# A change to a kernel

A Trainium2 kernel in raw Bass for eight cores. Each change is traced through the code before it is run; then its result is given, and at the end why.

## The inputs

From the reference program:

~~~python
kernel_name = 'mk_xattn_ffn_d1_seqx_r4_cef4a8'
~~~

The reference program's inputs, by name, type and shape, before any split over the cores:

~~~text
x: float32 [16, 256, 512]
ctx_2048: float32 [16, 256, 512]
L0_xattn_Wq: float32 [256, 256]
L0_xattn_bq: float32 [256]
L0_xattn_Wk: float32 [256, 256]
L0_xattn_bk: float32 [256]
L0_xattn_Wv: float32 [256, 256]
L0_xattn_bv: float32 [256]
L0_xattn_Wo: float32 [256, 256]
L0_xattn_bo: float32 [256]
L0_ffn_A: float32 [8, 64, 512]
L0_ffn_B: float32 [8, 512, 64]
L0_ffn_Wr: float32 [8, 512]
L0_ffn_br: float32 [8]
~~~

## The kernel

This version passes the check below. Parts that the changes do not touch are left out, as marked.

~~~python
from contextlib import ExitStack
import concourse.bass as bass
from concourse import mybir
F32 = mybir.dt.float32
F32R = mybir.dt.float32r
ALU = mybir.AluOpType
ACT = mybir.ActivationFunctionType
X_AXIS = mybir.AxisListType.X
P = 128
CORES = 8
ALL_BATCHES, C, T = 16, 256, 512
BATCHES = ALL_BATCHES // CORES
HEADS, KC = 16, 16
SCALE = float(KC) ** -0.5
E, R, D = 8, 64, 512
EPS = 1e-5
CH = C // P
DCH = D // P
QUADS = HEADS // 4
PIECES = T // P
STEPS = QUADS * PIECES
LAG = 6
UNITS = 4 * STEPS
S1_BANKS = 3
S2_BANKS = 3
TURN_EVERY = UNITS // QUADS
WARM_UPS = 3
WARM_ROWS, WARM_HIDDEN = 6, 3
PAIRS = HEADS // 2
HALF = P // 2
PARTS = 3
SPARE = 3
NORM = 14
QUAD_NORM = [0, 3, 7, 10]
ROUTE = 10
BLOCKS = T // 32
V_ROW = 3 * (KC + 1) + 32
BANK_TURNS = {
    "side": [("q1", 0), ("k1", 1), ("v0", 1), ("v1", 1), ("out0", 0), ("out1", 0), ("x_turn0", 0), ("x_turn1", 0),
             ("hidden0", 0), ("hidden_turn1", 0), ("y1", 0)],
# ... lines 41 to 47 left out
PROJECTIONS = [["k0", "q0", "k1", "q1"], ["k0", "k1", "q0", "q1"]]
STEPS_ALL = BATCHES * STEPS
PE_AT = {
# ... lines 51 to 57 left out
ACT_AT = {
    "value_first": (1, 0), "k0": (2, 2), "xn": [(1, 1), (1, 2)], "k1": (3, 2), "q0": (4, 3), "q1": (5, 2),
    "split_router": (5, 3), "value_second": [(7, 4), (14, 0)], "split_a": [(9, 0), (10, 0)],
    "split_b": [(20, 1), (21, 1)], "x_turn": [(29, 0), (30, 0)], "logits": (32, 1), "logit_exp": (32, 3),
    "hidden_turn": [(34, 0), (35, 0)],
}
DVE_AT = {
    "residual": [(25, 2), (27, 0)], "statistics2": [(25, 3), (27, 1)], "aggregate2": [(26, 1), (27, 3)],
    "x_turn": [(29, 1), (30, 1)], "route_start": (32, 1), "route_choice": (32, 2), "gate": (32, 3),
    "gate_hidden": [(33, 0), (34, 0)], "hidden_turn": [(34, 1), (35, 1)], "result0": (38, 0),
    "turn": [(4 * n + 10, 1) for n in range(BATCHES * QUADS - 1)],
    "normalise": [(11, 1), (15, 1), (19, 1), (23, 1), (27, 2), (31, 1), (35, 1)],
    "turn_back": {(16, 3): 1, (24, 1): 3, (33, 0): 5},
}
def s1_slot(unit):
    return unit + max(0, (unit - 2) // TURN_EVERY)
def turn_slot(n):
    return TURN_EVERY * (n + 1) + 2 + n
LAST_STEPS = STEPS_ALL + 1
LAST_UNITS = 4 * (LAST_STEPS - LAG)
def s2_places():
    places, free, last = [], [], {}
    for unit in range(BATCHES * UNITS):
        bank = unit % S2_BANKS if unit < LAST_UNITS else (unit - LAST_UNITS) % (S2_BANKS + 1)
        places.append(bank)
        free.append(last.get(bank))
        last[bank] = unit
    return places, free
S2_PLACE, S2_FREE = s2_places()
def stand_alone(eng, sem):
    eng.sem_inc(sem, 1)
def xattn_experts(nc, x, ctx_in, wq_t, wk_t, wv_t, wo_t, bq, bk, bv, bo, a_t, b_t, wr_t, br, out):
    with ExitStack() as stack:
        def sb(name, shape, dt=F32):
            return stack.enter_context(nc.sbuf_tensor(name, shape, dt))
        def bank(name):
            return stack.enter_context(nc.psum_tensor(name, [P, 512], F32))
        def sem(name):
            return stack.enter_context(nc.semaphore(name))
        def split(name, shape):
            return sb(f"{name}_hi", shape, F32R), sb(f"{name}_lo", shape, F32R)
# ... lines 99 to 126 left out
        max_rows = sb("max_rows", [4 * PIECES, 2, P], F32R)
        probs = sb("probs", [P, 2, 4, T])
        v_plain = sb("v_plain", [P, PIECES, C])
        v_ones = sb("v_ones", [P, QUADS, PIECES, V_ROW])
        turned = sb("turned", [P, BLOCKS, 32])
        inv_sum = sb("inv_sum", [P, BLOCKS, 1])
        normed = sb("normed", [P, BLOCKS, 32])
        heads = [sb(f"heads{c}", [P, T]) for c in range(CH)]
        x2 = [part[:, :, :].bitcast(F32) for part in (q_hi, k_hi)]
        xn2 = hidden = sb("row_tiles", [P, CH, T])
# ... lines 137 to 163 left out
        pv_bank = bank("pv_bank")
# ... lines 165 to 180 left out
        ident_set = sem("ident_set")
        passed = sem("passed")
# ... lines 183 to 195 left out
        exp_done = sem("exp_done")
        pv_done = sem("pv_done")
        norm_done = sem("norm_done")
        qk_ready = sem("qk_ready")
        qk_hi_done = sem("qk_hi_done")
        qk_raw_done = sem("qk_raw_done")
        qk_lo_done = sem("qk_lo_done")
# ... lines 203 to 208 left out
        out_ready = sem("out_ready")
# ... lines 210 to 230 left out
        xn2_done = sem("xn2_done")
        route_done = sem("route_done")
        exp_logit_done = sem("exp_logit_done")
        def quad_v(q):
            return v_ones[:, q, :, 0:4 * (KC + 1)].rearrange("p s (i k) -> p s i k", k=KC + 1)
        x_view = x.rearrange("b (c p) t -> b p c t", p=P)
        ctx_view = ctx_in.rearrange("b (c p) t -> b p c t", p=P)
        out_view = out.rearrange("b (c p) t -> b p c t", p=P)
        a_raw, b_raw = [ctx[0], xn[0]], [ctx[1], xn[1]]
        later_loads = [(wo[:, :, :], wo_t), (bo_sb[:, :], bo), (wr_raw[:, :, :], wr_t), (br_sb[:, :], br)]
        def projected(name, batch):
            return batch * 4 + PROJECTIONS[batch].index(name) + 1
        block = stack.enter_context(nc.Block())
        @block.sync
        def _(sp):
            def load_x(b):
                for c in range(CH):
                    sp.dma_start(xn[b][:, c, :], x_view[b, :, c, :]).then_inc(x_in[b][c], 16)
            def load_ctx(b):
                sp.dma_start(ctx[b][:, :, :], ctx_view[b, :, :, :]).then_inc(ctx_in_sem[b], 16)
# ... lines 251 to 265 left out
            def stack_max(n):
                b, q = n // QUADS, n % QUADS
                for m, done in enumerate((max_hi_done, max_lo_done)):
                    sp.wait_ge(done, n + 1)
                    to = q_stack[b][SPARE + 32 * m:P:HALF, 2 * q:2 * q + 2, :]
                    sp.dma_start(to.bitcast(F32), max_rows[:, m, :].bitcast(F32)).then_inc(max_rows_in[q], 16)
            def store(b, t):
                sp.wait_ge(y_done, b * 2 + (t + 1))
                stand_alone(sp, passed)
                sp.dma_start(out_view[b, :, t, :], y_out[:, t, :]).then_inc(out_stored[t], 16)
            def load_bias(to, bias, done):
                for side, half in enumerate(bias.rearrange("(m a) c -> a m c", a=2)[a] for a in range(2)):
                    sp.dma_start(to[HALF * side:HALF * side + HALF, :], half).then_inc(done, 16)
            load_x(0)
            load_ctx(0)
            sp.dma_start(wk_raw[:, :, :], wk_t).then_inc(first_weights_in[0], 16)
            sp.dma_start(wq_raw[:, :, :], wq_t).then_inc(first_weights_in[1], 16)
            load_bias(bk_sb, bk, bk_in)
            load_bias(bq_sb, bq, bq_in)
            sp.dma_start(wv[:, :, :], wv_t).then_inc(first_weights_in[2], 16)
            load_x(1)
            sp.dma_start(bv_sb[:, :], bv.partition_broadcast(P)).then_inc(bv_in, 16)
            def load_later_weights():
                for to, src in later_loads:
                    sp.dma_start(to, src).then_inc(later_weights_in, 16)
                sp.wait_ge(qk_ready, projected("q1", 0))
                sp.wait_ge(v_ready, 2)
                for half in range(2):
                    sp.dma_start(a_raw[half][:, :, :], a_t[:, 2 * half:2 * half + 2, :]).then_inc(a_in, 16)
            def load_b():
                sp.wait_ge(qk_ready, projected("q1", 1))
                sp.wait_ge(v_ready, 4)
                for half in range(2):
                    sp.dma_start(b_raw[half][:, :, :], b_t[:, 2 * half:2 * half + 2, :]).then_inc(b_in, 16)
            def load_x_again(b):
                for c in range(CH):
                    sp.wait_ge(stack_in[c], 2 * 96)
                sp.dma_start(x2[b], x_view[b, :, :, :]).then_inc(x_again_in[b], 16)
            stack_chunk(0, 0)
            load_ctx(1)
# ... lines 306 to 310 left out
            stack_max(1)
            for b in range(BATCHES):
                load_x_again(b)
            stack_max(2)
            load_b()
            for n in range(3, BATCHES * QUADS):
                stack_max(n)
            for b in range(BATCHES):
                for t in range(CH):
                    store(b, t)
            for t in range(CH):
                sp.wait_ge(out_stored[t], 16 * BATCHES)
        @block.gpsimd
        def _(pool):
            nc.gpsimd.memset(ident[:, :], 0.0).then_inc(ident_set, 1)
            nc.gpsimd.memset(v_ones[:, :, :, :], 0.0).then_inc(ident_set, 1)
            for e in range(E):
                last = nc.gpsimd.memset(rank[:, :, e:e + 1], float(E - e))
            last.then_inc(ident_set, 1)
            nc.gpsimd.memset(minus_half[:, :], -0.5).then_inc(ident_set, 1)
            pool.wait_ge(ident_set, 4)
            nc.gpsimd.affine_select(out=ident[:, :], in_=ident[:, :], compare_op=ALU.not_equal, fill=1.0, base=0,
                                    pattern=[[-1, P]], channel_multiplier=1).then_inc(ident_set, 1)
            for q in range(QUADS):
                last = nc.gpsimd.memset(quad_v(q)[:, :, :, KC:KC + 1], 1.0)
            last.then_inc(ident_set, 1)
            pool.wait_ge(ident_set, 6)
            def bias_v(b, q):
                pool.wait_ge(v_plain_done, b * 2 + 2)
                if b == 0 and q == 0:
                    pool.wait_ge(bv_in, 16)
                if b * STEPS + (4 * q + 4 - STEPS) > 0:
                    pool.wait_ge(pv_done, b * STEPS + (4 * q + 4 - STEPS))
                stand_alone(pool, passed)
                bias = bv_sb[:, 64 * q:64 * q + 64].rearrange("p (i k) -> p i k", k=KC)
                nc.gpsimd.tensor_tensor(
                    quad_v(q)[:, :, :, 0:KC], v_plain[:, :, 64 * q:64 * q + 64].rearrange("p s (i k) -> p s i k", k=KC),
                    bias.unsqueeze(1).to_broadcast([P, PIECES, 4, KC]), ALU.add).then_inc(v_ones_done, 1)
            def second_low(n):
                name = PROJECTIONS[1][n]
                hi, lo, c = *{"k": (k_hi, k_lo), "q": (q_hi, q_lo)}[name[0]], int(name[1])
                pool.wait_ge(qk_raw_done, n + 1)
                stand_alone(pool, passed)
                nc.gpsimd.tensor_tensor(lo[:, c, :], second_qk[n], hi[:, c, :], ALU.subtract).then_inc(qk_lo_done, 1)
            def normalise(batch, q):
                pool.wait_ge(norm_done, batch * NORM + (QUAD_NORM[q] + 2))
                stand_alone(pool, passed)
                half = slice(KC * (q % 2), KC * (q % 2) + KC)
                nc.gpsimd.tensor_tensor(normed[:, :, half], turned[:, :, 0:KC],
                                        inv_sum[:, :, :].to_broadcast([P, BLOCKS, KC]), ALU.mult).then_inc(norm_done, 1)
            def layernorm2(batch, c):
                pool.wait_ge(rstd2_done, batch * 2 + (c + 1))
                nc.gpsimd.tensor_scalar(xn2[:, c, :], x2[batch][:, c, :], mean_var2[:, c, 0:1], rstd2[:, c:c + 1],
                                        ALU.subtract, ALU.mult).then_inc(xn2_done, 1)
            def split_router():
                pool.wait_ge(weights_hi_done, 1)
                nc.gpsimd.tensor_tensor(wr_parts[1][:, :, :], wr_raw[:, :, :], wr_parts[0][:, :, :],
                                        ALU.subtract).then_inc(weights_lo_done, 1)
            def split_half(parts, raw, half, n):
                rows = slice(2 * half, 2 * half + 2)
                pool.wait_ge(weights_hi_done, n + 1)
                nc.gpsimd.tensor_tensor(parts[1][:, rows, :], raw[half][:, :, :], parts[0][:, rows, :],
                                        ALU.subtract).then_inc(weights_lo_done, 1)
            def root(b, stats, mean_var, var_eps, rstd, stats_sem, need, var_sem, var_count, rstd_sem):
                pool.wait_ge(stats_sem, need)
                stand_alone(pool, passed)
                nc.gpsimd.tensor_scalar(var_eps, mean_var, EPS, None, ALU.add).then_inc(var_sem, 1)
                pool.wait_ge(var_sem, var_count)
                nc.gpsimd.tensor_tensor(rstd, var_eps, minus_half[:, 0:rstd.shape[1]],
                                        ALU.pow).then_inc(rstd_sem, 1)
            def root1(batch):
                root(batch, stats1, mean_var1[:, :, 1], var_eps1[:, :], rstd1[:, :], stats1_done,
                     batch * 4 + 4, var1_done, batch + 1, rstd1_done)
            def set_shift1():
                nc.gpsimd.tensor_scalar(minus_mean1[:, :], mean_var1[:, :, 0], -1.0, None, ALU.mult).then_inc(shift1_done, 1)
                pool.wait_ge(rstd1_done, 2)
                pool.wait_ge(shift1_done, 1)
                nc.gpsimd.tensor_tensor(shift1[:, :], minus_mean1[:, :], rstd1[:, :], ALU.mult).then_inc(shift1_done, 1)
            nc.gpsimd.memset(q_stack[0][:, 4:8, :].bitcast(F32), 0.0).then_inc(q_stack_set[1], 1)
            root1(0)
            def root2(b, c):
                root(b, stats2, mean_var2[:, c:c + 1, 1], var_eps2[:, c:c + 1], rstd2[:, c:c + 1],
                     stats2_done, b * 4 + 2 * c + 2, var2_done, b * 2 + c + 1, rstd2_done)
# ... lines 394 to 400 left out
            for half in range(2):
                split_half(a_parts, a_raw, half, 1 + half)
            for q in range(2):
                normalise(0, q)
            for q in range(2):
                bias_v(1, q)
            normalise(0, 2)
            for half in range(2):
                split_half(b_parts, b_raw, half, 3 + half)
            bias_v(1, 2)
            normalise(0, 3)
            bias_v(1, 3)
            for c in range(CH):
                root2(0, c)
                layernorm2(0, c)
            normalise(1, 0)
            for c in range(CH):
                root2(1, c)
        @block.scalar
        def _(act):
            def exps(batch, step, i):
                act.wait_ge(s2_ready, batch * UNITS + (4 * step + i + 1))
                if i == 0:
                    if batch * STEPS + (step - 1) > 0:
                        act.wait_ge(pv_done, batch * STEPS + (step - 1))
                nc.scalar.activation(probs[:, step % 2, i ^ 1, :], s2_bank[S2_PLACE[batch * UNITS + 4 * step + i]][:, :], ACT.Exp,
                                     scale=SCALE).then_inc(exp_done, 1)
            def high_part(batch, name):
# ... lines 429 to 431 left out
                if batch > 0:
                    act.wait_ge(stack_in[chunk], batch * 96)
                nc.scalar.activation(hi[:, chunk, :], bank_of[name, batch][:, :], ACT.Identity,
                                     bias=bias[:, chunk:chunk + 1]).then_inc(qk_hi_done, 1)
# ... lines 436 to 438 left out
            def v_out(batch, half):
                act.wait_ge(v_ready, batch * 2 + (half + 1))
                if batch * 4 > 0:
                    act.wait_ge(v_ones_done, batch * 4)
                nc.scalar.copy(v_plain[:, 2 * half:2 * half + 2, :].rearrange("p s c -> p (s c)"),
                               bank_of[f"v{half}", batch][:, :]).then_inc(v_plain_done, 1)
            def max_high(n):
                act.wait_ge(max_turned, n + 1)
                if n:
                    act.wait_ge(max_rows_in[(n - 1) % QUADS], 32 * ((n - 1) // QUADS + 1))
                nc.scalar.copy(max_rows[:, 0, :], bank_of[f"max{n}", 0][0:4 * PIECES, 0:P]).then_inc(max_hi_done, 1)
            def x_turn(batch, t):
                act.wait_ge(x_turned, batch * 2 + (t + 1))
                if batch * 2 > 0:
                    act.wait_ge(y_ready, batch * 2)
                nc.scalar.copy(xn2_t_parts[0][:, t, :, :].rearrange("p d r -> p (d r)"),
                               bank_of[f"x_turn{t}", batch][:, :]).then_inc(xn2_t_hi_done, 1)
            def hidden_turn(batch, t):
                act.wait_ge(hidden_turned, batch * 2 + (t + 1))
                act.wait_ge(hidden_ready, batch * 2 + 2)
                nc.scalar.copy(hidden_t_parts[0][:, t, :, :].rearrange("p d r -> p (d r)"),
                               bank_of[f"hidden_turn{t}", batch][:, :]).then_inc(hidden_t_hi_done, 1)
            def layernorm1(c):
                act.wait_ge(shift1_done, 2)
                nc.scalar.activation(xn[1][:, c, :], xn[1][:, c, :], ACT.Identity, bias=shift1[:, c:c + 1],
                                     scale=rstd1[:, c:c + 1]).then_inc(xn_done, 1)
            def pair_heads(to, raw, kc):
                nc.scalar.copy(to[:, kc, :].rearrange("p (c a m) -> p c a m", c=CH, a=2),
                               raw[:, kc, :].rearrange("p (c m a) -> p c a m", c=CH, a=2)).then_inc(weights_paired, 1)
            def fill_rows(to, value, done):
                wide = to.shape[1] * T
                act.wait_ge(ident_set, 4)
                nc.scalar.activation(to.rearrange("p h t -> p (h t)"), minus_half[:, 0:1].to_broadcast([P, wide]),
                                     ACT.Copy, bias=value, scale=0.0).then_inc(done, 1)
            def split_router():
                act.wait_ge(later_weights_in, 16 * len(later_loads))
                nc.scalar.copy(wr_parts[0][:, :, :], wr_raw[:, :, :]).then_inc(weights_hi_done, 1)
            def split_half(parts, raw, half, loaded):
                act.wait_ge(loaded, 32)
                nc.scalar.copy(parts[0][:, 2 * half:2 * half + 2, :], raw[half][:, :, :]).then_inc(weights_hi_done, 1)
            def logits_out(batch):
                act.wait_ge(logits_ready, batch + 1)
                if batch > 0:
                    act.wait_ge(logit_turned, batch)
                nc.scalar.activation(logits_t[:, :], bank_of["logits", batch][0:E, 0:CH * P], ACT.Identity,
                                     bias=br_sb[:, 0:1]).then_inc(logits_t_done, 1)
            def logit_exp(batch):
                act.wait_ge(route_done, batch * ROUTE + 3)
                nc.scalar.activation(exp_logit[:, :, :], below_top[:, :, :], ACT.Exp).then_inc(exp_logit_done, 1)
            def step(g):
                for i in range(5):
# ... lines 490 to 507 left out
                        x_turn(0, ACT_AT["x_turn"].index(at))
                    if g % QUADS == 0 and 0 < g <= STEPS_ALL and i == 2:
                        max_high(g // QUADS - 1)
                    if at == ACT_AT["logits"]:
                        logits_out(0)
                    if at == ACT_AT["logit_exp"]:
                        logit_exp(0)
# ... lines 515 to 519 left out
            for n, (to, raw) in enumerate(((wk, wk_raw), (wq, wq_raw))):
                act.wait_ge(first_weights_in[n], 16)
                for kc in range(CH):
                    pair_heads(to, raw, kc)
# ... lines 524 to 541 left out
        def _(dve):
            def set_keys(c):
                nc.vector.memset(k_stack[0][:, 4 * c:4 * c + 4, :].bitcast(F32), 1.0).then_inc(k_stack_set[c], 1)
            def row_max(batch, q, piece, i):
                unit = batch * UNITS + 16 * q + 4 * piece + i
                dve.wait_ge(s1_ready, unit + 1)
                nc.vector.tensor_reduce(neg_max[:, q, i % 2, PIECES * (i // 2) + piece:PIECES * (i // 2) + piece + 1],
                                        s1_bank[s1_slot(unit) % S1_BANKS][:, :], X_AXIS, ALU.max,
                                        negate=True).then_inc(max_done, 1)
            def max_low(n):
                dve.wait_ge(max_hi_done, n + 1)
                nc.vector.tensor_tensor(max_rows[:, 1, :], bank_of[f"max{n}", 0][0:4 * PIECES, 0:P], max_rows[:, 0, :],
                                        ALU.subtract).then_inc(max_lo_done, 1)
            def low_part(name):
                chunk = int(name[1])
                hi, lo, bias = {"k": (k_hi, k_lo, bk_sb), "q": (q_hi, q_lo, bq_sb)}[name[0]]
                dve.wait_ge(qk_hi_done, projected(name, 0))
                nc.vector.scalar_tensor_tensor(
                    out=lo[:, chunk, :], in0=bank_of[name, 0][:, :], scalar=bias[:, chunk:chunk + 1],
                    in1=hi[:, chunk, :], op0=ALU.add, op1=ALU.subtract).then_inc(qk_lo_done, 1)
            def turn_quad(batch, q):
                first = batch * NORM + QUAD_NORM[q]
                if first > 0:
                    dve.wait_ge(norm_done, first)
                dve.wait_ge(pv_done, batch * STEPS + (4 * q + 4))
                nc.vector.transpose(turned[:, :, :].rearrange("p n k -> p (n k)"),
                                    pv_bank[:, :]).then_inc(norm_done, 1)
            def normalise(batch, q):
                first = batch * NORM + QUAD_NORM[q]
                dve.wait_ge(norm_done, first + 1)
                nc.vector.reciprocal(inv_sum[:, :, :], turned[:, :, KC:KC + 1]).then_inc(norm_done, 1)
                if batch == 0 or q == 0:
                    return
                dve.wait_ge(norm_done, first + 2)
                half = slice(KC * (q % 2), KC * (q % 2) + KC)
                nc.vector.tensor_tensor(normed[:, :, half], turned[:, :, 0:KC],
                                        inv_sum[:, :, :].to_broadcast([P, BLOCKS, KC]),
                                        ALU.mult).then_inc(norm_done, 1)
            def turn_back(batch, q):
                dve.wait_ge(norm_done, batch * NORM + (QUAD_NORM[q] + 3))
                if batch > 0:
                    dve.wait_ge(out_ready, batch * 2)
                nc.vector.transpose(heads[q // 2][:, :], normed[:, :, :].rearrange("p n k -> p (n k)")).then_inc(norm_done, 1)
            def turned_low(batch, parts, name, t, need_sem, need, done):
                dve.wait_ge(need_sem, need)
                hi, lo = (part[:, t, :, :].rearrange("p d r -> p (d r)") for part in parts)
                nc.vector.tensor_tensor(lo, bank_of[f"{name}{t}", batch][:, :], hi, ALU.subtract).then_inc(done, 1)
            def statistics(c, source, stats, done):
                nc.vector.bn_stats(stats[:, c, :], source[:, c, :]).then_inc(done, 1)
            def mean_variance(batch, c, stats, mean_var, done, need):
                dve.wait_ge(done, batch * 4 + need)
                stand_alone(dve, passed)
                nc.vector.bn_aggr(mean_var[:, c, :], stats[:, c, :]).then_inc(done, 1)
            def scale_rows(c, to, source, mean_var, rstd, done):
                nc.vector.tensor_scalar(to[:, c, :], source[:, c, :], mean_var[:, c, 0:1], rstd[:, c:c + 1],
                                        ALU.subtract, ALU.mult).then_inc(done, 1)
            def statistics1(batch, c):
                dve.wait_ge(x_in[batch][c], 16)
                statistics(c, xn[batch], stats1, stats1_done)
            def layernorm1(c):
                dve.wait_ge(rstd1_done, 1)
                scale_rows(c, xn[0], xn[0], mean_var1, rstd1, xn_done)
            def residual(batch, c):
                dve.wait_ge(out_ready, batch * 2 + (c + 1))
                dve.wait_ge(later_weights_in, 16 * len(later_loads))
                dve.wait_ge(x_again_in[batch], 16)
                nc.vector.scalar_tensor_tensor(
                    out=x2[batch][:, c, :], in0=bank_of[f"out{c}", batch][:, :], scalar=bo_sb[:, c:c + 1],
                    in1=x2[batch][:, c, :], op0=ALU.add, op1=ALU.add).then_inc(x2_done, 1)
            def statistics2(batch, c):
                dve.wait_ge(x2_done, batch * 2 + (c + 1))
                statistics(c, x2[batch], stats2, stats2_done)
            def layernorm2(batch, c):
                dve.wait_ge(rstd2_done, batch * 2 + (c + 1))
                scale_rows(c, xn2, x2[batch], mean_var2, rstd2, xn2_done)
# ... lines 617 to 654 left out
            def gate_hidden(batch, t):
                dve.wait_ge(route_done, batch * ROUTE + ROUTE)
                dve.wait_ge(hidden_ready, batch * 2 + (t + 1))
                nc.vector.tensor_tensor(
                    hidden[:, t, :].rearrange("p (e r) -> p e r", e=E),
                    bank_of[f"hidden{t}", batch][:, :].rearrange("p (e r) -> p e r", e=E),
                    gate[:, t, :].unsqueeze(2).to_broadcast([P, E, R]), ALU.mult).then_inc(hidden_done, 1)
            def result(batch, t):
                dve.wait_ge(y_ready, batch * 2 + (t + 1))
                if batch > 0:
                    dve.wait_ge(out_stored[t], batch * 16)
                nc.vector.tensor_tensor(y_out[:, t, :], bank_of[f"y{t}", batch][:, :], x2[batch][:, t, :],
                                        ALU.add).then_inc(y_done, 1)
            def step(g):
                for i in range(4):
                    at = (g, i)
                    if g < STEPS_ALL:
                        row_max(g // STEPS, g % STEPS // PIECES, g % PIECES, i)
                    if g % QUADS == 0 and 0 < g <= STEPS_ALL and i == 2:
                        max_low(g // QUADS - 1)
                    if at in DVE_AT["normalise"]:
                        n = DVE_AT["normalise"].index(at)
                        normalise(n // QUADS, n % QUADS)
                    if at in DVE_AT["turn_back"]:
                        n = DVE_AT["turn_back"][at]
                        turn_back(n // QUADS, n % QUADS)
                    if at in DVE_AT["residual"]:
                        residual(0, DVE_AT["residual"].index(at))
                    if at in DVE_AT["statistics2"]:
# ... lines 684 to 700 left out
                        turned_low(0, hidden_t_parts, "hidden_turn", t, hidden_t_hi_done, t + 1, hidden_t_lo_done)
                    if at == DVE_AT["result0"]:
                        result(0, 0)
                    if at in DVE_AT["turn"]:
                        n = DVE_AT["turn"].index(at)
                        turn_quad(n // QUADS, n % QUADS)
            def finish():
                turn_quad(1, 3)
                normalise(1, 3)
                turn_back(1, 3)
                for c in range(CH):
                    residual(1, c)
                    statistics2(1, c)
                    mean_variance(1, c, stats2, mean_var2, stats2_done, 2 * c + 1)
                for c in range(CH):
                    layernorm2(1, c)
                result(0, 1)
                for t in range(CH):
                    turned_low(1, xn2_t_parts, "x_turn", t, xn2_t_hi_done, t + 3, xn2_t_lo_done)
                route_start(1)
                route_choice(1)
                route_gate(1)
                for t in range(CH):
                    gate_hidden(1, t)
                for t in range(CH):
                    turned_low(1, hidden_t_parts, "hidden_turn", t, hidden_t_hi_done, t + 3, hidden_t_lo_done)
                for t in range(CH):
                    result(1, t)
# ... lines 729 to 748 left out
        def _(pe):
            def operands(batch, s, i):
                q, piece = s // PIECES, s % PIECES
                rows, pair = slice(HALF * (i % 2), HALF * (i % 2) + HALF), 2 * q + i // 2
                return q_stack[batch][rows, pair, :], k_stack[batch][rows, pair, :], slice(P * piece, P * piece + P)
            def wait_for_slot(slot):
                last = slot - S1_BANKS
                turns = max(0, (last - 1) // (TURN_EVERY + 1))
                if turns and last == turn_slot(turns - 1):
                    pe.wait_ge(max_lo_done, turns)
                elif last >= 0:
                    pe.wait_ge(max_done, last - turns + 1)
# ... lines 761 to 770 left out
            def scores_less_max(batch, s, i):
# ... lines 772 to 780 left out
                elif S2_PLACE[unit] == S2_BANKS:
                    pe.wait_ge(max_lo_done, BATCHES * QUADS)
                nc.tensor.matmul(s2_bank[S2_PLACE[unit]][:, :], keys[:, rows], queries,
                                 start=True, stop=True).then_inc(s2_ready, 1)
            def probs_times_v(batch, s):
                q, piece = s // PIECES, s % PIECES
                if piece == 0:
                    pe.wait_ge(v_ones_done, batch * 4 + (q + 1))
                    last = QUAD_NORM[q - 1] if q else QUAD_NORM[QUADS - 1] - NORM
                    if batch * NORM + (last + 1) > 0:
                        pe.wait_ge(norm_done, batch * NORM + (last + 1))
                pe.wait_ge(exp_done, batch * UNITS + (4 * s + 4))
                for i in range(4):
                    last = nc.tensor.matmul(pv_bank[32 * i:32 * i + 32, :], v_ones[:, q, piece, (KC + 1) * i:(KC + 1) * i + 32],
                                            probs[:, s % 2, i, :], start=piece == 0, stop=piece == PIECES - 1)
                last.then_inc(pv_done, 1)
            bank_free = {
                ("v0", 0): (qk_lo_done, 1), ("v1", 0): (qk_lo_done, 2), ("k0", 1): (qk_lo_done, 3),
# ... lines 799 to 813 left out
            def wait_for_bank(name, batch):
                if (name, batch) in bank_free:
                    pe.wait_ge(*bank_free[name, batch])
            def products(chunks):
                return [(part, other, chunk) for part, other in ((0, 0), (0, 1), (1, 0)) for chunk in range(chunks)]
            def project(name, batch, weights, source, c, kc):
                last = nc.tensor.matmul(bank_of[name, batch][:, :], weights[:, kc, P * c:P * c + P],
                                        source[batch][:, kc, :], start=kc == 0, stop=kc == CH - 1)
                if kc == CH - 1:
                    last.then_inc(qk_ready, 1)
            def keep_warm(n):
                for _ in range(n):
                    nc.tensor.matmul(pv_bank[:, :], b_parts[0][:, 0, 0:P], a_parts[0][:, 0, :], start=True, stop=True)
            def key(batch, c, kc):
                if kc == 0:
                    wait_for_bank(f"k{c}", batch)
                    pe.wait_ge(ctx_in_sem[batch], 16)
                if batch == 0:
                    pe.wait_ge(weights_paired, kc + 1)
                project(f"k{c}", batch, wk, ctx, c, kc)
            def query(batch, c, kc):
                if kc == 0:
                    wait_for_bank(f"q{c}", batch)
                    pe.wait_ge(xn_done, batch * 2 + 2)
                if batch == 0:
                    pe.wait_ge(weights_paired, CH + kc + 1)
                project(f"q{c}", batch, wq, xn, c, kc)
# ... lines 841 to 851 left out
            def output(batch, c, kc):
                if kc == 0:
                    wait_for_bank(f"out{c}", batch)
                    pe.wait_ge(later_weights_in, 16 * len(later_loads))
                pe.wait_ge(norm_done, batch * NORM + (QUAD_NORM[2 * kc + 1] + 4))
                last = nc.tensor.matmul(bank_of[f"out{c}", batch][:, :], wo[:, kc, P * c:P * c + P],
                                        heads[kc][:, :], start=kc == 0, stop=kc == 1)
                if kc == 1:
                    last.then_inc(out_ready, 1)
            def turn_max(n):
                if n < BATCHES * QUADS - 1:
# ... lines 863 to 869 left out
            def turn_x(batch, t):
                wait_for_bank(f"x_turn{t}", batch)
                pe.wait_ge(xn2_done, batch * 2 + (t + 1))
                for d in range(DCH):
                    last = nc.tensor.transpose(bank_of[f"x_turn{t}", batch][:, P * d:P * d + P],
                                               xn2[:, t, P * d:P * d + P], ident[:, :])
                last.then_inc(x_turned, 1)
# ... lines 877 to 882 left out
                    last = nc.tensor.matmul(bank_of["logits", batch][0:E, 0:CH * P], wr_parts[w_part][:, d, :],
                                            xn2_t_parts[part][:, :, d, :], start=n == 0, stop=n == 11)
                last.then_inc(logits_ready, 1)
            def turn_logits(batch):
                wait_for_bank("logit_turn", batch)
                pe.wait_ge(logits_t_done, batch + 1)
                stand_alone(pe, passed)
                for t in range(CH):
                    last = nc.tensor.transpose(bank_of["logit_turn", batch][:, E * t:E * t + E],
                                               logits_t[:, P * t:P * t + P], ident[0:E, 0:E])
                last.then_inc(logit_turned, 1)
# ... lines 894 to 906 left out
            def turn_hidden(batch, t):
                wait_for_bank(f"hidden_turn{t}", batch)
                pe.wait_ge(hidden_done, batch * 2 + (t + 1))
                for d in range(DCH):
                    last = nc.tensor.transpose(bank_of[f"hidden_turn{t}", batch][:, P * d:P * d + P],
                                               hidden[:, t, P * d:P * d + P], ident[:, :])
                last.then_inc(hidden_turned, 1)
            def expert_out(batch, t, unit):
                if unit == 0:
                    wait_for_bank(f"y{t}", batch)
                    pe.wait_ge(weights_lo_done, 5)
                    pe.wait_ge(hidden_t_hi_done, batch * 2 + (t + 1))
                for n in range(2 * unit, 2 * unit + 2):
                    if n == 2 * DCH:
                        pe.wait_ge(hidden_t_lo_done, batch * 2 + (t + 1))
                    part, b_part, d = products(DCH)[n]
                    last = nc.tensor.matmul(bank_of[f"y{t}", batch][:, :], hidden_t_parts[part][:, t, d, :],
                                            b_parts[b_part][:, d, :], start=n == 0, stop=n == 11)
                if unit == 5:
                    last.then_inc(y_ready, 1)
# ... lines 927 to 970 left out
            def finish():
                for c in range(CH):
                    output(1, c, 0)
                for unit in range(2):
                    expert_out(0, 1, unit)
                for c in range(CH):
                    output(1, c, 1)
                for unit in range(2, 6):
                    expert_out(0, 1, unit)
                keep_warm(WARM_ROWS)
                for t in range(CH):
                    turn_x(1, t)
                for unit in range(3):
                    expert_in(1, 0, unit)
                router(1)
                expert_in(1, 0, 3)
                turn_logits(1)
                for unit in range(4):
                    expert_in(1, 1, unit)
                keep_warm(WARM_HIDDEN)
                turn_hidden(1, 0)
                expert_out(1, 0, 0)
                turn_hidden(1, 1)
                for unit in range(1, 6):
                    expert_out(1, 0, unit)
                for unit in range(6):
                    expert_out(1, 1, unit)
            pe.wait_ge(ident_set, 6)
            for _ in range(WARM_UPS):
                nc.tensor.matmul(pv_bank[:, :], ident[:, :], v_ones[:, :, :, :].rearrange("p q s v -> p (q s v)")[:, 0:T],
                                 start=True, stop=True)
# ... lines 1002 to 1011 left out
def kernel(**inputs):
# ... lines 1013 to 1017 left out
    def columns(w):
        return w.reshape(w.shape[0], -1, P).transpose(2, 1, 0)
    def by_chunk(w):
        return w.reshape(CH, HEADS // CH, KC, -1).transpose(0, 2, 1, 3).reshape(HEADS * KC, -1)
    def chunks(v):
        return v.reshape(CH, P).transpose(1, 0)
# ... lines 1024 to 1041 left out
    args = [nc.dram_tensor(name, v.shape, mybir.dt.from_np(v.dtype), kind="ExternalInput").ap()
            for name, v in in_maps[0].items()]
    args.append(nc.dram_tensor("out_dram", (BATCHES, C, T), F32, kind="ExternalOutput").ap())
# ... lines 1045 to 1048 left out
~~~

## The check

Each version is built for the chip and then run in the instruction-level simulator with its race detector on. The run must end, and the outputs must be finite and agree with the reference within bounds. A version can fail by a data race, a semaphore race, a deadlock, NaN or inf, wrong values, a read of memory that it has not written, or a refusal by the build. The simulator fills memory that was never written with NaN and refuses most reads of bytes that still belong to an earlier tile. The race detector takes semaphore waits and drains, with what follows from them, as order. Queue order serves between TensorE's matmuls and transposes, except in the row-tile case below; on another engine it does not order a compute instruction's write after an earlier compute instruction's read, whatever the distance. It also counts as data races, when nothing orders them, two engines on one PSUM bank and 32-partition quadrant, reads included; two matmuls from different row tiles of one tiling mode into one bank and quadrant; and two Pool instructions in which different Q7 cores both read or both write the same 16 partitions, the cores being counted from each operand's start partition. A wait on an engine's compute instruction covers its earlier compute instructions. Most reads of SBUF or PSUM bytes last written under another tensor's name are refused, padding included.

## Change 1, to the kernel above

~~~diff
--- before.py
+++ after.py
@@ -30,11 +30,10 @@
 HALF = P // 2
 PARTS = 3
 SPARE = 3
-NORM = 14
-QUAD_NORM = [0, 3, 7, 10]
+PLAIN_PAIRS = 3
+LAST_TURNED = 2 * PLAIN_PAIRS
 ROUTE = 10
 BLOCKS = T // 32
-V_ROW = 3 * (KC + 1) + 32
 BANK_TURNS = {
     "side": [("q1", 0), ("k1", 1), ("v0", 1), ("v1", 1), ("out0", 0), ("out1", 0), ("x_turn0", 0), ("x_turn1", 0),
              ("hidden0", 0), ("hidden_turn1", 0), ("y1", 0)],
@@ -58,16 +57,14 @@
 ACT_AT = {
     "value_first": (1, 0), "k0": (2, 2), "xn": [(1, 1), (1, 2)], "k1": (3, 2), "q0": (4, 3), "q1": (5, 2),
     "split_router": (5, 3), "value_second": [(7, 4), (14, 0)], "split_a": [(9, 0), (10, 0)],
-    "split_b": [(20, 1), (21, 1)], "x_turn": [(29, 0), (30, 0)], "logits": (32, 1), "logit_exp": (32, 3),
+    "value_copy": [(4 * n + 10, 2) for n in range(LAST_TURNED)], "split_b": [(20, 1), (21, 1)], "x_turn": [(29, 0), (30, 0)], "logits": (32, 1), "logit_exp": (32, 3),
     "hidden_turn": [(34, 0), (35, 0)],
 }
 DVE_AT = {
     "residual": [(25, 2), (27, 0)], "statistics2": [(25, 3), (27, 1)], "aggregate2": [(26, 1), (27, 3)],
     "x_turn": [(29, 1), (30, 1)], "route_start": (32, 1), "route_choice": (32, 2), "gate": (32, 3),
     "gate_hidden": [(33, 0), (34, 0)], "hidden_turn": [(34, 1), (35, 1)], "result0": (38, 0),
-    "turn": [(4 * n + 10, 1) for n in range(BATCHES * QUADS - 1)],
-    "normalise": [(11, 1), (15, 1), (19, 1), (23, 1), (27, 2), (31, 1), (35, 1)],
-    "turn_back": {(16, 3): 1, (24, 1): 3, (33, 0): 5},
+    "turn": (4 * LAST_TURNED + 10, 1), "normalise": (4 * LAST_TURNED + 11, 1), "invert": [(16, 3), (24, 0), (32, 0)],
 }
 def s1_slot(unit):
     return unit + max(0, (unit - 2) // TURN_EVERY)
@@ -127,10 +124,12 @@
         max_rows = sb("max_rows", [4 * PIECES, 2, P], F32R)
         probs = sb("probs", [P, 2, 4, T])
         v_plain = sb("v_plain", [P, PIECES, C])
-        v_ones = sb("v_ones", [P, QUADS, PIECES, V_ROW])
-        turned = sb("turned", [P, BLOCKS, 32])
+        v_ones = sb("v_ones", [P, QUADS, PIECES, P])
+        value_sums = [sb(f"value_sums{n}", [P, T]) for n in range(2)]
+        sums = sb("sums", [P, T])
+        turned = sums[:, :].rearrange("p (n k) -> p n k", k=32)
         inv_sum = sb("inv_sum", [P, BLOCKS, 1])
-        normed = sb("normed", [P, BLOCKS, 32])
+        normed = value_sums[1][:, :].rearrange("p (n k) -> p n k", k=32)
         heads = [sb(f"heads{c}", [P, T]) for c in range(CH)]
         x2 = [part[:, :, :].bitcast(F32) for part in (q_hi, k_hi)]
         xn2 = hidden = sb("row_tiles", [P, CH, T])
@@ -196,6 +195,11 @@
         exp_done = sem("exp_done")
         pv_done = sem("pv_done")
         norm_done = sem("norm_done")
+        value_out = sem("value_out")
+        sums_in = sem("sums_in")
+        odd_in = sem("odd_in")
+        inverse_done = sem("inverse_done")
+        heads_done = sem("heads_done")
         qk_ready = sem("qk_ready")
         qk_hi_done = sem("qk_hi_done")
         qk_raw_done = sem("qk_raw_done")
@@ -231,8 +235,10 @@
         xn2_done = sem("xn2_done")
         route_done = sem("route_done")
         exp_logit_done = sem("exp_logit_done")
+        def side(q):
+            return slice(KC * (q % 2), KC * (q % 2) + KC)
         def quad_v(q):
-            return v_ones[:, q, :, 0:4 * (KC + 1)].rearrange("p s (i k) -> p s i k", k=KC + 1)
+            return v_ones[:, q, :, :].rearrange("p s (i k) -> p s i k", k=32)[:, :, :, side(q)]
         x_view = x.rearrange("b (c p) t -> b p c t", p=P)
         ctx_view = ctx_in.rearrange("b (c p) t -> b p c t", p=P)
         out_view = out.rearrange("b (c p) t -> b p c t", p=P)
@@ -285,6 +291,20 @@
             sp.dma_start(wv[:, :, :], wv_t).then_inc(first_weights_in[2], 16)
             load_x(1)
             sp.dma_start(bv_sb[:, :], bv.partition_broadcast(P)).then_inc(bv_in, 16)
+            def gather_sums(n):
+                sp.wait_ge(value_out, n + 1)
+                if n % 2 == 0 and n > 0:
+                    sp.wait_ge(heads_done, n // 2)
+                if n % 2:
+                    sp.wait_ge(sums_in, 64 * n)
+                at, to = KC * ((n + 1) % 2), KC * (n % 2)
+                for i in range(4):
+                    sp.dma_start(sums[32 * i + to:32 * i + to + KC, :],
+                                 value_sums[n % 2][32 * i + at:32 * i + at + KC, :]).then_inc(sums_in, 16)
+                if n % 2:
+                    for i in range(4):
+                        rows = slice(32 * i + KC, 32 * i + 2 * KC)
+                        sp.dma_start(value_sums[0][rows, :], value_sums[1][rows, :]).then_inc(odd_in, 16)
             def load_later_weights():
                 for to, src in later_loads:
                     sp.dma_start(to, src).then_inc(later_weights_in, 16)
@@ -311,9 +331,12 @@
             stack_max(1)
             for b in range(BATCHES):
                 load_x_again(b)
+            gather_sums(0)
             stack_max(2)
             load_b()
             for n in range(3, BATCHES * QUADS):
+                if n - 2 < LAST_TURNED:
+                    gather_sums(n - 2)
                 stack_max(n)
             for b in range(BATCHES):
                 for t in range(CH):
@@ -323,7 +346,7 @@
         @block.gpsimd
         def _(pool):
             nc.gpsimd.memset(ident[:, :], 0.0).then_inc(ident_set, 1)
-            nc.gpsimd.memset(v_ones[:, :, :, :], 0.0).then_inc(ident_set, 1)
+            nc.gpsimd.memset(v_ones[:, :, :, :], 1.0).then_inc(ident_set, 1)
             for e in range(E):
                 last = nc.gpsimd.memset(rank[:, :, e:e + 1], float(E - e))
             last.then_inc(ident_set, 1)
@@ -331,10 +354,7 @@
             pool.wait_ge(ident_set, 4)
             nc.gpsimd.affine_select(out=ident[:, :], in_=ident[:, :], compare_op=ALU.not_equal, fill=1.0, base=0,
                                     pattern=[[-1, P]], channel_multiplier=1).then_inc(ident_set, 1)
-            for q in range(QUADS):
-                last = nc.gpsimd.memset(quad_v(q)[:, :, :, KC:KC + 1], 1.0)
-            last.then_inc(ident_set, 1)
-            pool.wait_ge(ident_set, 6)
+            pool.wait_ge(ident_set, 5)
             def bias_v(b, q):
                 pool.wait_ge(v_plain_done, b * 2 + 2)
                 if b == 0 and q == 0:
@@ -344,7 +364,7 @@
                 stand_alone(pool, passed)
                 bias = bv_sb[:, 64 * q:64 * q + 64].rearrange("p (i k) -> p i k", k=KC)
                 nc.gpsimd.tensor_tensor(
-                    quad_v(q)[:, :, :, 0:KC], v_plain[:, :, 64 * q:64 * q + 64].rearrange("p s (i k) -> p s i k", k=KC),
+                    quad_v(q), v_plain[:, :, 64 * q:64 * q + 64].rearrange("p s (i k) -> p s i k", k=KC),
                     bias.unsqueeze(1).to_broadcast([P, PIECES, 4, KC]), ALU.add).then_inc(v_ones_done, 1)
             def second_low(n):
                 name = PROJECTIONS[1][n]
@@ -352,12 +372,13 @@
                 pool.wait_ge(qk_raw_done, n + 1)
                 stand_alone(pool, passed)
                 nc.gpsimd.tensor_tensor(lo[:, c, :], second_qk[n], hi[:, c, :], ALU.subtract).then_inc(qk_lo_done, 1)
-            def normalise(batch, q):
-                pool.wait_ge(norm_done, batch * NORM + (QUAD_NORM[q] + 2))
-                stand_alone(pool, passed)
-                half = slice(KC * (q % 2), KC * (q % 2) + KC)
-                nc.gpsimd.tensor_tensor(normed[:, :, half], turned[:, :, 0:KC],
-                                        inv_sum[:, :, :].to_broadcast([P, BLOCKS, KC]), ALU.mult).then_inc(norm_done, 1)
+            def normalise(pair):
+                pool.wait_ge(inverse_done, pair + 1)
+                pool.wait_ge(odd_in, 64 * (pair + 1))
+                if pair == 2:
+                    pool.wait_ge(out_ready, 2)
+                nc.gpsimd.tensor_tensor(heads[pair % 2][:, :], value_sums[0][:, :], sums[:, :],
+                                        ALU.mult).then_inc(heads_done, 1)
             def layernorm2(batch, c):
                 pool.wait_ge(rstd2_done, batch * 2 + (c + 1))
                 nc.gpsimd.tensor_scalar(xn2[:, c, :], x2[batch][:, c, :], mean_var2[:, c, 0:1], rstd2[:, c:c + 1],
@@ -401,19 +422,17 @@
             for half in range(2):
                 split_half(a_parts, a_raw, half, 1 + half)
             for q in range(2):
-                normalise(0, q)
-            for q in range(2):
                 bias_v(1, q)
-            normalise(0, 2)
+            normalise(0)
+            bias_v(1, 2)
             for half in range(2):
                 split_half(b_parts, b_raw, half, 3 + half)
-            bias_v(1, 2)
-            normalise(0, 3)
             bias_v(1, 3)
+            normalise(1)
             for c in range(CH):
                 root2(0, c)
                 layernorm2(0, c)
-            normalise(1, 0)
+            normalise(2)
             for c in range(CH):
                 root2(1, c)
         @block.scalar
@@ -442,6 +461,14 @@
                     act.wait_ge(v_ones_done, batch * 4)
                 nc.scalar.copy(v_plain[:, 2 * half:2 * half + 2, :].rearrange("p s c -> p (s c)"),
                                bank_of[f"v{half}", batch][:, :]).then_inc(v_plain_done, 1)
+            def value_copy(n):
+                act.wait_ge(pv_done, PIECES * (n + 1))
+                if n % 2 == 0 and n > 0:
+                    act.wait_ge(heads_done, n // 2)
+                elif n > 1:
+                    act.wait_ge(odd_in, 64 * (n // 2))
+                    act.wait_ge(sums_in, 64 * (n - 1))
+                nc.scalar.copy(value_sums[n % 2][:, :], pv_bank[:, :]).then_inc(value_out, 1)
             def max_high(n):
                 act.wait_ge(max_turned, n + 1)
                 if n:
@@ -508,6 +535,8 @@
                         x_turn(0, ACT_AT["x_turn"].index(at))
                     if g % QUADS == 0 and 0 < g <= STEPS_ALL and i == 2:
                         max_high(g // QUADS - 1)
+                    if at in ACT_AT["value_copy"]:
+                        value_copy(ACT_AT["value_copy"].index(at))
                     if at == ACT_AT["logits"]:
                         logits_out(0)
                     if at == ACT_AT["logit_exp"]:
@@ -559,29 +588,31 @@
                 nc.vector.scalar_tensor_tensor(
                     out=lo[:, chunk, :], in0=bank_of[name, 0][:, :], scalar=bias[:, chunk:chunk + 1],
                     in1=hi[:, chunk, :], op0=ALU.add, op1=ALU.subtract).then_inc(qk_lo_done, 1)
-            def turn_quad(batch, q):
-                first = batch * NORM + QUAD_NORM[q]
+            def turn_quad(n):
+                first = 3 * (n - LAST_TURNED)
                 if first > 0:
                     dve.wait_ge(norm_done, first)
-                dve.wait_ge(pv_done, batch * STEPS + (4 * q + 4))
+                else:
+                    dve.wait_ge(heads_done, PLAIN_PAIRS)
+                dve.wait_ge(pv_done, PIECES * (n + 1))
                 nc.vector.transpose(turned[:, :, :].rearrange("p n k -> p (n k)"),
                                     pv_bank[:, :]).then_inc(norm_done, 1)
-            def normalise(batch, q):
-                first = batch * NORM + QUAD_NORM[q]
+            def normalise(n):
+                first = 3 * (n - LAST_TURNED)
+                at = KC if n % 2 == 0 else 0
                 dve.wait_ge(norm_done, first + 1)
-                nc.vector.reciprocal(inv_sum[:, :, :], turned[:, :, KC:KC + 1]).then_inc(norm_done, 1)
-                if batch == 0 or q == 0:
-                    return
+                nc.vector.reciprocal(inv_sum[:, :, :], turned[:, :, at:at + 1]).then_inc(norm_done, 1)
                 dve.wait_ge(norm_done, first + 2)
-                half = slice(KC * (q % 2), KC * (q % 2) + KC)
-                nc.vector.tensor_tensor(normed[:, :, half], turned[:, :, 0:KC],
+                nc.vector.tensor_tensor(normed[:, :, side(n)], turned[:, :, side(n)],
                                         inv_sum[:, :, :].to_broadcast([P, BLOCKS, KC]),
                                         ALU.mult).then_inc(norm_done, 1)
-            def turn_back(batch, q):
-                dve.wait_ge(norm_done, batch * NORM + (QUAD_NORM[q] + 3))
-                if batch > 0:
-                    dve.wait_ge(out_ready, batch * 2)
-                nc.vector.transpose(heads[q // 2][:, :], normed[:, :, :].rearrange("p n k -> p (n k)")).then_inc(norm_done, 1)
+            def turn_back():
+                dve.wait_ge(norm_done, 6)
+                dve.wait_ge(out_ready, 2)
+                nc.vector.transpose(heads[1][:, :], normed[:, :, :].rearrange("p n k -> p (n k)")).then_inc(heads_done, 1)
+            def invert(pair):
+                dve.wait_ge(sums_in, 128 * (pair + 1))
+                nc.vector.reciprocal(sums[:, :], sums[:, :]).then_inc(inverse_done, 1)
             def turned_low(batch, parts, name, t, need_sem, need, done):
                 dve.wait_ge(need_sem, need)
                 hi, lo = (part[:, t, :, :].rearrange("p d r -> p (d r)") for part in parts)
@@ -672,12 +703,10 @@
                         row_max(g // STEPS, g % STEPS // PIECES, g % PIECES, i)
                     if g % QUADS == 0 and 0 < g <= STEPS_ALL and i == 2:
                         max_low(g // QUADS - 1)
-                    if at in DVE_AT["normalise"]:
-                        n = DVE_AT["normalise"].index(at)
-                        normalise(n // QUADS, n % QUADS)
-                    if at in DVE_AT["turn_back"]:
-                        n = DVE_AT["turn_back"][at]
-                        turn_back(n // QUADS, n % QUADS)
+                    if at == DVE_AT["normalise"]:
+                        normalise(LAST_TURNED)
+                    if at in DVE_AT["invert"]:
+                        invert(DVE_AT["invert"].index(at))
                     if at in DVE_AT["residual"]:
                         residual(0, DVE_AT["residual"].index(at))
                     if at in DVE_AT["statistics2"]:
@@ -701,13 +730,12 @@
                         turned_low(0, hidden_t_parts, "hidden_turn", t, hidden_t_hi_done, t + 1, hidden_t_lo_done)
                     if at == DVE_AT["result0"]:
                         result(0, 0)
-                    if at in DVE_AT["turn"]:
-                        n = DVE_AT["turn"].index(at)
-                        turn_quad(n // QUADS, n % QUADS)
+                    if at == DVE_AT["turn"]:
+                        turn_quad(LAST_TURNED)
             def finish():
-                turn_quad(1, 3)
-                normalise(1, 3)
-                turn_back(1, 3)
+                turn_quad(LAST_TURNED + 1)
+                normalise(LAST_TURNED + 1)
+                turn_back()
                 for c in range(CH):
                     residual(1, c)
                     statistics2(1, c)
@@ -786,12 +814,14 @@
                 q, piece = s // PIECES, s % PIECES
                 if piece == 0:
                     pe.wait_ge(v_ones_done, batch * 4 + (q + 1))
-                    last = QUAD_NORM[q - 1] if q else QUAD_NORM[QUADS - 1] - NORM
-                    if batch * NORM + (last + 1) > 0:
-                        pe.wait_ge(norm_done, batch * NORM + (last + 1))
+                    n = batch * QUADS + q
+                    if n > LAST_TURNED:
+                        pe.wait_ge(norm_done, 1)
+                    elif n > 0:
+                        pe.wait_ge(value_out, n)
                 pe.wait_ge(exp_done, batch * UNITS + (4 * s + 4))
                 for i in range(4):
-                    last = nc.tensor.matmul(pv_bank[32 * i:32 * i + 32, :], v_ones[:, q, piece, (KC + 1) * i:(KC + 1) * i + 32],
+                    last = nc.tensor.matmul(pv_bank[32 * i:32 * i + 32, :], v_ones[:, q, piece, 32 * i:32 * i + 32],
                                             probs[:, s % 2, i, :], start=piece == 0, stop=piece == PIECES - 1)
                 last.then_inc(pv_done, 1)
             bank_free = {
@@ -853,7 +883,7 @@
                 if kc == 0:
                     wait_for_bank(f"out{c}", batch)
                     pe.wait_ge(later_weights_in, 16 * len(later_loads))
-                pe.wait_ge(norm_done, batch * NORM + (QUAD_NORM[2 * kc + 1] + 4))
+                pe.wait_ge(heads_done, batch * 2 + (kc + 1))
                 last = nc.tensor.matmul(bank_of[f"out{c}", batch][:, :], wo[:, kc, P * c:P * c + P],
                                         heads[kc][:, :], start=kc == 0, stop=kc == 1)
                 if kc == 1:
@@ -995,7 +1025,7 @@
                     expert_out(1, 0, unit)
                 for unit in range(6):
                     expert_out(1, 1, unit)
-            pe.wait_ge(ident_set, 6)
+            pe.wait_ge(ident_set, 5)
             for _ in range(WARM_UPS):
                 nc.tensor.matmul(pv_bank[:, :], ident[:, :], v_ones[:, :, :, :].rearrange("p q s v -> p (q s v)")[:, 0:T],
                                  start=True, stop=True)
~~~

### Trace

1. Hunks in order.
 - Constants: `NORM`, `QUAD_NORM`, `V_ROW` go; `PLAIN_PAIRS = 3`, `LAST_TURNED = 6` come.
 - Schedules: ACT gets `value_copy` at (10,2), (14,2), (18,2), (22,2), (26,2), (30,2). DVE keeps one `turn` (34,1) and one `normalise` (35,1), and gets `invert` at (16,3), (24,0), (32,0).
 - Buffers: `v_ones` widens to 128 columns per piece; `value_sums[0..1]` and `sums` are new; `turned` becomes a view of `sums`, `normed` a view of `value_sums[1]`.
 - Semaphores: `value_out`, `sums_in`, `odd_in`, `inverse_done`, `heads_done`.
 - `quad_v` selects 16 of every 32 columns.
 - SP: `gather_sums(n)` for n = 0..5, between the `stack_max` calls.
 - Pool: memset 1.0, one `ident_set` increment fewer, `normalise(pair)`, a new order.
 - ACT: `value_copy`. DVE: `turn_quad`, `normalise`, `turn_back`, `invert`. PE: new waits in `probs_times_v` and `output`, and `ident_set` 5.

2. Layout. For even q, `side(q)` is 0:16, so in each 32-column group columns 0..15 hold values and 16..31 hold ones; for odd q the halves swap. The matmul over `v_ones[:, q, piece, 32 * i:32 * i + 32]` puts values in `pv_bank` rows 32i+side and the sum, 16 times, in the other half. For n=0, `at`=16 and `to`=0: `sums` rows 32i..32i+15 take the even sums. For n=1, `at`=0, `to`=16: rows 32i+16.. take the odd sums, and the odd values go into `value_sums[0]` rows 32i+16... The product thus has head values at 32i+16*(q%2)+k, the row order that `turn_back` formerly gave. All 128 rows of `sums` are written before `invert`.

3. `ident_set`. Increments are ident, `v_ones`, rank, `minus_half`, then affine_select: five. Pool and PE both wait for 5, and `fill_rows` waits for 4. The warm-up view is 4*4*128 = 2048 columns, so 0:512 is inside it. `bias_v` writes only the value side, and q keeps its parity in batch 1, so the ones survive.

4. Is `value_sums[0]` reused safely? Readers are gather n's sum DMAs and Pool's `normalise`; writers are ACT and the odd DMAs. At n=2 ACT waits `heads_done` 1, set after Pool waited `odd_in` 64 and `inverse_done` 1, which followed `sums_in` 128. At n=4 it waits 2. The odd DMAs of n=1 overwrite rows that gather 0 read; `sp.wait_ge(sums_in, 64 * n)` gives 64, all of gather 0. At n=3 it is 192, and at n=5 it is 320. Closed.

5. `value_sums[1]`: at n=3 ACT waits `odd_in` 64 and `sums_in` 128; at n=5, 128 and 256. Both readers of the previous odd copy are then complete. Could increments of a later gather fill these counts? Gather 2 issues only after `heads_done` 1, hence after `sums_in` 128; gather 1 issues only after 64; gather 3's odd copies follow `value_copy(3)`, which waited 64. No wait is met by the wrong DMA, which matters because the Trainium skill's DMA page warns that two in-flight transfers on one semaphore can satisfy a wait early.

6. `sums`: gather 2 and 4 wait `heads_done` 1 and 2, after Pool's read and DVE's in-place reciprocal. Gather 1, 3, 5 write the other half, behind the even gather on SP, and `invert` waits 128, 256, 384. `turn_quad(6)` overwrites `sums` after `heads_done` 3, and writing `normed` over `value_sums[1]` follows on the same chain, since `normalise(2)` waited `odd_in` 192.

7. `pv_bank` is read now by ACT. It waits `pv_done` 4(n+1); PE starts quad n after `value_out` n for n=1..6, and quad 7 after `norm_done` 1, the transpose of quad 6. `turn_quad(7)` waits `norm_done` 3 and `pv_done` 32. `keep_warm` in `finish` comes after `output(1, c, 1)`, which waits `heads_done` 4, after `turn_back` and so after the last DVE read. PE and ACT never hold the bank together.

8. `heads`. Pairs 0, 1, 2 write `heads[0]`, `heads[1]`, `heads[0]`; pair 2 waits `out_ready` 2, the end of both batch-0 outputs. `turn_back` writes `heads[1]` after `norm_done` 6 and `out_ready` 2. `output` waits `heads_done` 1, 2, 3, 4. The fourth increment is DVE's, after DVE itself saw 3, so increments from two engines stay ordered. In the turned path n=6 takes its sum from column 16 and n=7 from column 0; both sides of `normed` are filled.

9. Deadlock through SP? Gather 0 waits for ACT (10,2), before `stack_max(2)`, whose maxima come at (12,2). Gather 1 needs (14,2), before `stack_max(3)` at (16,2). Gather 3 needs (22,2), before `stack_max(5)` at (24,2). Gather 5 needs (30,2), before `stack_max(7)` at (32,2). In each case the gather depends on an earlier step than the maxima behind it. `load_b`, ahead of gather 1, waits only for batch-1 projections and values; ACT's own `value_second` entry at (14,0) already needs those values.

10. Deadlock through Pool and DVE? `invert(0)` at (16,3) needs ACT (14,2). `normalise(0)` follows `bias_v(1,1)`, which needs `pv_done` 8 and `v_plain_done` 4. ACT (18,2) needs `heads_done` 1, available by then. `normalise(1)` follows both `split_b` halves (ACT (20,1), (21,1)) and `bias_v(1,3)` with `pv_done` 16; `invert(1)` at (24,0) needs ACT (22,2). DVE's `residual` at (25,2) and ACT (26,2) come later. `normalise(2)` follows `root2(0, c)`, fed by `aggregate2` at (26,1) and (27,3), and `invert(2)` at (32,0) needs ACT (30,2). `turn_quad(6)` at (34,1) then finds `heads_done` 3.

11. Could ACT at (4n+10, 2) stop PE before pv step 4n+3? DVE formerly waited for the same `pv_done` at (4n+10, 1). The exact PE place and ACT loop are in the left-out parts of `step` and `scores_less_max`. With three score banks, ACT has freed early units of the current step before slot 2, so PE has room to reach that product. No cycle follows from printed lines, though this is not fully provable.

12. Operand legality. ACT copies PSUM to SBUF in fp32; Pool touches only SBUF; DMAs are SBUF to SBUF within rows; DVE's reciprocal is in place with equal patterns. `quad_v` has four dims with s and i mergeable. `turned` and `normed` are views, so bytes keep one tensor name. Sums are positive exponentials.

13. Space. `v_ones` grows from 5312 to 8192 bytes; `value_sums` and `sums` add 6144; `turned` and `normed` remove 4096. Net growth is 4928 bytes per partition. The total cannot be formed, because allocations are left out. Residual uses of removed names in left-out lines likewise cannot be checked.

14. Weighing. No fault was found. The riskiest access is the odd-row DMA into `value_sums[0]` over rows that gather n-1 reads, closed by `sp.wait_ge(sums_in, 64 * n)`; the remaining doubt is ACT's wait place and space. The forecast is that the version should pass.

Verdict before the run: it passes the check (chance of passing: 82 in 100).

### Result

The version passed the check. It also gave the right result on a Trainium2 chip.

## Why change 1 passed

A near version failed with a semaphore race:

~~~text
SemaphoreRace: SP (I-155) waits for semaphore $144 sums_in >= 64, which can be met by SP (I-137) (incremented it to 16), SP (I-138) (incremented it to 32), SP (I-139) (incremented it to 48), SP (I-140) (incremented it to 64) and also by SP (I-150) (incremented it to 80), SP (I-151) (incremented it to 96), SP (I-152) (incremented it to 112), SP (I-153) (incremented it to 128): on hardware the wait may pass after either.
~~~

From that version to this one:

~~~diff
--- before.py
+++ after.py
@@ -296,4 +296,6 @@
                 if n % 2 == 0 and n > 0:
                     sp.wait_ge(heads_done, n // 2)
+                if n % 2:
+                    sp.wait_ge(sums_in, 64 * n)
                 at, to = KC * ((n + 1) % 2), KC * (n % 2)
                 for i in range(4):
@@ -301,5 +303,4 @@
                                  value_sums[n % 2][32 * i + at:32 * i + at + KC, :]).then_inc(sums_in, 16)
                 if n % 2:
-                    sp.wait_ge(sums_in, 64 * n)
                     for i in range(4):
                         rows = slice(32 * i + KC, 32 * i + 2 * KC)
~~~

The easiest place to break is the odd trip of `gather_sums`. Its copies into `value_sums[0][rows, :]`, rows 32i+16 to 32i+31, overwrite what the previous even trip's four sum DMAs read. Each trip adds 4 × 16 = 64 to `sums_in`, so `sp.wait_ge(sums_in, 64 * n)` asks for every earlier trip: 64, 192 and 320 at n = 1, 3, 5.

The count is the same in the near version; only the wait's place differs. There it stood after the trip's own four sum DMAs, so eight could be in flight on one semaphore. The message shows it: I-155 waits for 64, I-137 to I-140 bring the count to 64, and I-150 to I-153 carry it on to 128. The first four are likely gather 0, the others gather 1.

The message states the rule: increments of either group can meet that wait. The Trainium skill's DMA page supplies the chip's reason: a later DMA's early engine completions can fill the count, so bytes of the earlier one may still be moving. Moved before the sum DMAs, the wait can be met only by the earlier trips. The even trips are held by `sp.wait_ge(heads_done, n // 2)`, which follows `sums_in` 128 and 256. This version passed on the chip; no chip run of the near one is shown.

The trace in hindsight. The forecast was right. Steps 4 and 5 decided it: 64, 192 and 320 on the wait, and "gather 1 issues only after 64", which is the ordering that the near version lacked. Step 12 is false in "DMAs are SBUF to SBUF within rows": the sum DMAs move 16 partitions, from 32i+16 to 32i on even trips and from 32i to 32i+16 on odd ones; only the odd-value copies keep their rows. Step 11 rested on left-out parts of `step` and `scores_less_max`, and step 13 could not form the total. The result settles both doubts for this program: ACT's wait closes no cycle, and the buffers fit.

To carry over. When several DMA batches count on one semaphore, check that the next batch's increments are ordered after the wait for the earlier batches, or after the increments which that wait counts: where they are ordered after neither, the right count can be filled by either.
